# A change to a kernel

A Trainium2 kernel in raw Bass. Each change is traced through the code before it is run; then its result is given, and at the end why.

## The inputs

From the reference program:

~~~python
kernel_name = 'mk_cond_seq_d1_seqx_r8_de44b3'
~~~

The reference program's inputs, by name, type and shape:

~~~text
x: float32 [8, 128, 256]
pos_BxS: int32 [8, 128]
cond_2048: float32 [8, 256]
L0_cond_ln1_w: float32 [256]
L0_cond_ln1_tw: float32 [256, 256]
L0_cond_ln2_w: float32 [256]
L0_cond_ln2_tw: float32 [256, 256]
L0_cond_Wq: float32 [256, 256]
L0_cond_Wk: float32 [32, 256]
L0_cond_Wv: float32 [32, 256]
L0_cond_Wo: float32 [256, 256]
L0_cond_Wg: float32 [1024, 256]
L0_cond_Wu: float32 [1024, 256]
L0_cond_Wd: float32 [256, 1024]
~~~

## The kernel

This version passes the check below. Parts that the changes do not touch are left out, as marked.

~~~python
from contextlib import ExitStack
import numpy as np
import concourse.bass as bass
from concourse import mybir
F32 = mybir.dt.float32
F32R = mybir.dt.float32r
I32 = mybir.dt.int32
ALU = mybir.AluOpType
ACT = mybir.ActivationFunctionType
AX = mybir.AxisListType
P = 128
B, S, D = 8, 128, 256
HEADS, HD = 8, 32
INTER = 1024
EPS = 1e-6
ROPE_BASE = 10000.0
T = B * S
KT = D // P
QKV = HEADS * HD + 2 * HD
NR = HEADS + 1
HALF = HD // 2
PAIRS = B // 2
HT = T // 2
HB = B // 2
IT = INTER // P
WIDE = 512
SCALE = float(np.float32(1.0) / np.sqrt(np.float32(HD)))
TWO_PI = 2.0 * np.pi
def _cut(x, bits):
    e = np.floor(np.log2(x)) - (bits - 1)
# ... lines 31 to 38 stand in the diff
C_COND, C_LN1, C_LN2, C_FREQ = 0, KT * B, KT * B + KT, KT * B + 2 * KT
C_SMALL = C_FREQ + HALF
C_IDENT, C_MASK, C_SEL = 0, P, P + HEADS
# ... lines 42 to 51 stand in the diff
        def sb(name, shape, dt=F32):
            return ctx.enter_context(nc.sbuf_tensor(name, shape, dt))
        def sem(name):
            return ctx.enter_context(nc.semaphore(name))
        small = sb("small", [P, C_SMALL])
        pos_i = sb("pos_i", [P, B], I32)
        const = sb("const", [P, C_CONST])
        x = sb("x", [P, KT, T])
        tw1_s = sb("tw1_s", [P, KT, D])
        tw2_s = sb("tw2_s", [P, KT, D])
        wqkv_s, wqkv_h, wqkv_l = (sb("wqkv_" + n, [P, KT, QKV], d) for n, d in (("s", F32), ("h", F32R), ("l", F32R)))
# ... lines 63 to 65 left out
        ones = sb("ones", [P, P])
        eps = sb("eps", [P, 1])
        sel = sb("sel", [MROWS, 2, P], F32R)
        gain1 = sb("gain1", [P, KT, B])
# ... lines 70 to 73 left out
        square = sb("square", [P, KT, HT])
        square_sum = sb("square_sum", [P, T])
# ... lines 76 to 78 left out
        trig = sb("trig", [P, 2, B, HALF])
        rope_c = sb("rope_c", [P, B, 2, HALF])
        rope_s = sb("rope_s", [P, B, 2, HALF])
        rms_ln = sb("rms_ln", [P, B])
        rstd1 = sb("rstd1", [P, B])
# ... lines 84 to 86 left out
        parts = sb("parts", [P, 2, NR, STACK, HD], F32R)
        v = sb("v", [P, B, HD])
        q_t = sb("q_t", [KD, QK_RING, HEADS, S], F32R)
        k_t = sb("k_t", [KD, QK_RING, S], F32R)
# ... lines 91 to 93 left out
        top_rows = sb("top_rows", [MROWS, 2, HEADS, S], F32R)
        prob = sb("prob", [P, 2, HEADS, S])
# ... lines 96 to 103 left out
        act_h = sb("act_h", [P, 3, WIDE], F32R)
        act_l = sb("act_l", [P, 3, WIDE], F32R)
        def bank(name):
            return ctx.enter_context(nc.psum_tensor(name, [P, WIDE], F32))
        a_ring = [bank(f"a_ring{i}") for i in range(2)]
        v_ring = [bank(f"v_ring{i}") for i in range(2)]
        s_ring = [bank(f"s_ring{i}") for i in range(2)]
# ... lines 111 to 117 stand in the diff
        scale1_done, scale2_done, gain1_ready, gain2_ready = sem("scale1_done"), sem("scale2_done"), sem("gain1_ready"), sem("gain2_ready")
        tab_step = sem("tab_step")
        trig_ready, table_ready = sem("trig_ready"), sem("table_ready")
        sq_ready, sqsum_ready, ss_done, ln1_ready, rstd1_ready = sem("sq_ready"), sem("sqsum_ready"), sem("ss_done"), sem("ln1_ready"), sem("rstd1_ready")
        xg_ready, xh_ready, xl_ready = sem("xg_ready"), sem("xh_ready"), sem("xl_ready")
        xl_late_ready = sem("xl_late_ready")
        wqkvh_ready, wqkvl_ready = sem("wqkvh_ready"), sem("wqkvl_ready")
        wh_ready, wl_ready = sem("wh_ready"), sem("wl_ready")
        qkv_done, qkv_read = sem("qkv_done"), sem("qkv_read")
        rope_step = sem("rope_step")
        turned_ready, hi_ready, lo_ready = sem("turned_ready"), sem("hi_ready"), sem("lo_ready")
        a_full, a_free = sem("a_full"), sem("a_free")
        v_full, v_free = sem("v_full"), sem("v_free")
        top_hi, top_ready, rows_ready, top_t_ready = sem("top_hi"), sem("top_ready"), sem("rows_ready"), sem("top_t_ready")
        s_full, s_free = sem("s_full"), sem("s_free")
        pv_done, sumln_ready, suminv_ready, ctxn_ready, ctxh_ready, ctxl_ready = (
            sem("pv_done"), sem("sumln_ready"), sem("suminv_ready"), sem("ctxn_ready"), sem("ctxh_ready"), sem("ctxl_ready"))
        sq2_ready, sq2sum_ready, rstd2_ready = sem("sq2_ready"), sem("sq2sum_ready"), sem("rstd2_ready")
        h2_ready, h2h_ready, h2l_ready = sem("h2_ready"), sem("h2h_ready"), sem("h2l_ready")
        acth_ready, actl_ready = sem("acth_ready"), sem("actl_ready")
        down_done = sem("down_done")
        y_ready, stored = sem("y_ready"), sem("stored")
        ident = const[:, C_IDENT:C_IDENT + P]
        def toks(b, n=1):
            return slice(b * S, (b + n) * S)
        def half(h):
            return slice(h * HT, (h + 1) * HT)
# ... lines 145 to 170 stand in the diff
        @block.sync
        def _(sp):
# ... lines 173 to 181 stand in the diff
                if n >= W_RING:
                    sp.wait_ge(wl_ready, n - W_RING + 1)
                sp.dma_start(w_s[:, n % W_RING, :], weights[:, n, :]).then_inc(ld_w[n % W_RING], 16)
            od = out_t.rearrange("(k p) n -> p k n", p=P)
            for h in range(2):
                for m in range(KT):
                    sp.wait_ge(y_ready, KT * h + m + 1)
                    sp.dma_start(od[:, m, half(h)], x[:, m, half(h)]).then_inc(stored, 16)
            sp.wait_ge(stored, 16 * 2 * KT)
        @block.tensor
        def _(pe):
            def a_slot(key):
                n = A_AT[key]
                if n >= 2:
                    pe.wait_ge(a_free, n - 1)
                return a_ring[n % 2]
            def v_slot(key):
                n = V_AT[key]
                if n >= 2:
                    pe.wait_ge(v_free, n - 1)
                return v_ring[n % 2]
            def three_pass(dst, pairs, first=True, last=True):
                terms = [t for wh, wl, xh, xl in pairs for t in ((wh, xh), (wh, xl), (wl, xh))]
                for n, (w, d) in enumerate(terms):
                    mm = pe.matmul(dst, w, d, start=first and n == 0, stop=last and n == len(terms) - 1)
                return mm
            def scales(tw, ld, dst, done):
                pe.wait_ge(ld, 16)
                for m in range(KT):
                    for k in range(KT):
                        mm = pe.matmul(dst[:, m * B:(m + 1) * B], tw[:, k, m * P:(m + 1) * P],
                                       small[:, C_COND + k * B:C_COND + (k + 1) * B], start=k == 0, stop=k == KT - 1)
# ... lines 214 to 223 stand in the diff
                terms = [t for k in range(KT) for t in (
                    (norm_h[:, k, toks(b)], wqkv_h[:, k, :]), (norm_l[:, k, toks(b)], wqkv_h[:, k, :]),
                    (norm_h[:, k, toks(b)], wqkv_l[:, k, :]))]
# ... lines 227 to 269 stand in the diff
                    pe.wait_ge(ctxn_ready, b)
                for n, w in enumerate((v[:, b, :], ones[:, 0:HD])):
                    for t in range(KT):
                        for j in range(4):
                            at = n * KT * S + t * S
                            mm = pe.matmul(pv_bank[HD * j:HD * (j + 1), at:at + S], w, prob[:, b % 2, 4 * t + j, :],
                                           start=True, stop=True, tile_position=(0, HD * j))
                mm.then_inc(pv_done, 1)
            def out_project(h):
                pe.wait_ge(wl_ready, 1)
                pe.wait_ge(ctxh_ready, HB * (h + 1))
                pe.wait_ge(ctxl_ready, HB * (h + 1))
                for m in range(KT):
                    dst = v_slot(("wo", h, m))
                    three_pass(dst[:, :], [(w_h[:, 0, k * D + m * P:k * D + (m + 1) * P], w_l[:, 0, k * D + m * P:k * D + (m + 1) * P], ctx_h[:, k, half(h)], ctx_l[:, k, half(h)])
                                           for k in range(KT)]).then_inc(v_full, 1)
            def sum_squares(h):
                pe.wait_ge(sq2sum_ready, h + 1)
                dst = a_slot(("ss", h))
                pe.matmul(dst[:, :], ones[:, :], square_sum[:, half(h)], start=True, stop=True).then_inc(a_full, 1)
            def gate_up(h, i):
                if i == 0:
                    pe.wait_ge(h2h_ready, KT * (h + 1))
                    pe.wait_ge(h2l_ready, KT * (h + 1))
                pe.wait_ge(wl_ready, gate_chunk(i) + 2)
                for slot, key, n, full in ((a_slot, "g", gate_chunk(i), a_full), (v_slot, "u", gate_chunk(i) + 1, v_full)):
                    dst = slot((key, h, i))
                    cols = [slice(k * 2 * P + i % 2 * P, k * 2 * P + i % 2 * P + P) for k in range(KT)]
                    three_pass(dst[:, :], [(w_h[:, n, cols[k]], w_l[:, n, cols[k]], norm_h[:, k, half(h)], norm_l[:, k, half(h)])
                                           for k in range(KT)]).then_inc(full, 1)
            def down(h, i):
                n = h * IT + i
                chunk = gate_chunk(i) + 2
                pe.wait_ge(wl_ready, chunk + 1)
                pe.wait_ge(actl_ready, n + 1)
                if i == 0 and h == 0:
                    pe.wait_ge(s_free, 2 * B)
                if i == 0 and h == 1:
                    pe.wait_ge(y_ready, KT)
                for m in range(KT):
                    r = slice(i % 2 * D + m * P, i % 2 * D + (m + 1) * P)
# ... lines 311 to 366 stand in the diff
        @block.scalar
        def _(act_e):
            act_e.dma_start(pos_i[:, :], pos).then_inc(ld_pos, 16)
            def copy(dst, src):
                return nc.scalar.activation(dst, src, ACT.Copy)
            def cut_x(p):
# ... lines 373 to 379 stand in the diff
            def cut_weight(n):
                act_e.wait_ge(ld_w[n % W_RING], 16 * (n // W_RING + 1))
                copy(w_h[:, n, :], w_s[:, n % W_RING, :]).then_inc(wh_ready, 1)
            def take(key):
# ... lines 384 to 410 stand in the diff
                    act_e.wait_ge(suminv_ready, b)
                nc.scalar.activation(sum_ln[:, :], pv_bank[:, KT * S:2 * KT * S], ACT.Ln).then_inc(sumln_ready, 1)
                act_e.wait_ge(sumln_ready, b + 1)
                if b >= 2:
                    act_e.wait_ge(ctxn_ready, b - 1)
                nc.scalar.activation(sum_inv[:, b % 2, :], sum_ln[:, :], ACT.Exp, scale=-1.0).then_inc(suminv_ready, 1)
            def cut_ctx(b):
                act_e.wait_ge(ctxn_ready, b + 1)
                copy(ctx_h[:, :, toks(b)], ctx_n[:, b % 2, :, :]).then_inc(ctxh_ready, 1)
            def square_x2(h):
                for m in range(KT):
                    act_e.wait_ge(v_free, V_AT[("wo", h, m)] + 1)
                    if h:
                        act_e.wait_ge(sq2sum_ready, h)
                    nc.scalar.activation(square[:, m, :], x[:, m, half(h)], ACT.Square).then_inc(sq2_ready, 1)
            def root2(h):
                src = take(("ss", h))
                if h:
                    act_e.wait_ge(h2_ready, KT * h)
                nc.scalar.activation(rstd2[:, :], src[:, :], ACT.Ln, scale=1.0 / D, bias=eps[:, 0:1]).then_inc(a_free, 1)
                act_e.wait_ge(a_free, A_AT[("ss", h)] + 1)
                nc.scalar.activation(rstd2[:, :], rstd2[:, :], ACT.Exp, scale=-0.5).then_inc(rstd2_ready, 1)
            def cut_h2(h):
                for k in range(KT):
                    act_e.wait_ge(h2_ready, KT * h + k + 1)
                    copy(norm_h[:, k, half(h)], norm[:, k, :]).then_inc(h2h_ready, 1)
            def silu(h, i):
                n = h * IT + i
                src = take(("g", h, i))
# ... lines 440 to 498 stand in the diff
            table = [0]
            def tab(ins):
                table[0] += 1
                ins.then_inc(tab_step, 1)
                dve.wait_ge(tab_step, table[0])
# ... lines 504 to 510 stand in the diff
                dve.wait_ge(done, 1)
                for k in range(KT):
                    ve.tensor_scalar(dst[:, k, :], scale[:, k * B:(k + 1) * B], 1.0, small[:, c_ln + k:c_ln + k + 1],
# ... lines 514 to 524 stand in the diff
                                 ALU.mult).then_inc(xg_ready, 1)
            def rest_x(p):
                r = toks(2 * p, 2)
                dve.wait_ge(xh_ready, p + 1)
                ve.tensor_tensor(norm_l[:, :, r], norm[:, :, toks(2 * (p % 2), 2)], norm_h[:, :, r].bitcast(F32), ALU.subtract).then_inc(xl_ready, 1)
# ... lines 530 to 537 stand in the diff
                src = qkv_bank[:, 0:NR * HD].rearrange("p (h a d) -> p h a d", h=NR, a=2)
                ve.tensor_tensor(by_cos[:, :, :], qkv_bank[:, 0:NR * HD].rearrange("p (h d) -> p h d", h=NR),
                                 rope_c[:, b, :, :].rearrange("p a d -> p (a d)").unsqueeze(1).to_broadcast([P, NR, HD]),
                                 ALU.mult).then_inc(rope_step, 1)
                for a in range(2):
                    ve.tensor_tensor(by_sin[:, :, :].rearrange("p h (a d) -> p h a d", a=2)[:, :, a, :], src[:, :, 1 - a, :],
                                     rope_s[:, b, a, :].unsqueeze(1).to_broadcast([P, NR, HALF]),
                                     ALU.mult).then_inc(rope_step, 1)
                ve.tensor_scalar(v[:, b, :], qkv_bank[:, NR * HD:QKV], rstd1[:, b:b + 1], None, ALU.mult).then_inc(qkv_read, 1)
# ... lines 547 to 577 left out
            def residual1(h):
                for m in range(KT):
                    n = V_AT[("wo", h, m)]
                    dve.wait_ge(v_full, n + 1)
                    ve.tensor_tensor(x[:, m, half(h)], v_ring[n % 2][:, :], x[:, m, half(h)], ALU.add).then_inc(v_free, 1)
            def add_squares2(h):
                dve.wait_ge(sq2_ready, KT * (h + 1))
                ve.tensor_tensor(square_sum[:, half(h)], square[:, 0, :], square[:, 1, :], ALU.add).then_inc(sq2sum_ready, 1)
# ... lines 586 to 598 left out
            def activate(h, i):
# ... lines 600 to 609 left out
                ve.tensor_tensor(act_l[:, n % 3, :], act[:, n % 2, :], act_h[:, n % 3, :].bitcast(F32),
                                 ALU.subtract).then_inc(actl_ready, 1)
            def residual2(h):
                dve.wait_ge(down_done, IT * (h + 1))
                for m in range(KT):
                    ve.tensor_tensor(x[:, m, half(h)], s_ring[m][:, :], x[:, m, half(h)], ALU.add).then_inc(y_ready, 1)
            ve.memset(eps[:, :], EPS).then_inc(eps_ready, 1)
            dve.wait_ge(ld_pos, 16)
            dve.wait_ge(ld_small, 16)
# ... lines 619 to 624 stand in the diff
            dve.wait_ge(table_ready, 1)
            ve.scalar_tensor_tensor(out=angle[:, :, :], in0=angle[:, :, :], scalar=float(np.pi / 2), in1=turns[:, :, :],
                                    op0=ALU.add, op1=ALU.add).then_inc(table_ready, 1)
# ... lines 628 to 672 stand in the diff
        def _(pool):
            gp = nc.gpsimd
            gp.memset(ones[:, :], 1.0).then_inc(ones_ready, 1)
            def rest_weight(n):
                pool.wait_ge(wh_ready, n + 1)
                gp.tensor_tensor(w_l[:, n, :], w_s[:, n % W_RING, :], w_h[:, n, :].bitcast(F32), ALU.subtract).then_inc(wl_ready, 1)
            def add_squares(h):
                pool.wait_ge(sq_ready, h + 1)
                gp.tensor_tensor(square_sum[:, half(h)], square[:, 0, :], square[:, 1, :], ALU.add).then_inc(sqsum_ready, 1)
            def rest_x(p):
                r = toks(2 * p, 2)
                pool.wait_ge(xh_ready, p + 1)
                gp.tensor_tensor(norm_l[:, :, r], norm[:, :, toks(2 * (p % 2), 2)], norm_h[:, :, r].bitcast(F32), ALU.subtract).then_inc(xl_late_ready, 1)
            def rest_turned(b):
                pool.wait_ge(hi_ready, 2 * (b + 1))
                if b >= 2:
                    pool.wait_ge(a_full, A_AT[("q", b - 2, 1)] + 1)
                for heads, lo in ((slice(0, HEADS), 1), (slice(HEADS, NR), 2)):
                    gp.tensor_tensor(parts[:, b % 2, heads, lo, :], turned[:, b % 2, heads, :],
                                     parts[:, b % 2, heads, 0, :].bitcast(F32), ALU.subtract).then_inc(lo_ready, 1)
            def spread_top(p):
                pool.wait_ge(a_free, A_AT[("top", p)] + 1)
                if p >= 2:
                    pool.wait_ge(s_full, 4 * (p - 1))
                gp.tensor_tensor(top_rows[:, p % 2, :, :], top_t[:, p % 2, :].unsqueeze(1).to_broadcast([MROWS, HEADS, S]),
                                 const[0:MROWS, C_MASK:C_MASK + HEADS].unsqueeze(2).to_broadcast([MROWS, HEADS, S]),
                                 ALU.mult).then_inc(rows_ready, 1)
            def rest_ctx(b):
# ... lines 701 to 730 stand in the diff
    from concourse import mybir as _mybir
    from concourse.bass_utils import run_bass_kernel_spmd as _run
    def rows(a):
        a = np.asarray(a)
        return a.reshape(KT, P, -1).transpose(1, 0, 2).reshape(P, -1)
    def turned(a):
        return np.ascontiguousarray(np.asarray(a).T)
    freq = (np.float32(1.0) / np.float32(ROPE_BASE) ** (np.arange(0, HD, 2, dtype=np.float32) / np.float32(HD))).astype(np.float32)
    const = np.zeros((P, C_CONST), np.float32)
    const[:, C_IDENT:C_IDENT + P] = np.eye(P, dtype=np.float32)
# ... lines 741 to 763 left out
    for name, a in arrays.items():
        a = np.ascontiguousarray(a)
        feeds[f"in_{name}"] = a
        args.append(nc.dram_tensor(f"in_{name}", a.shape, _mybir.dt.from_np(a.dtype), kind="ExternalInput").ap())
# ... lines 768 to 771 left out
~~~

## The check

Each version is built for the chip and then run in the instruction-level simulator with its race detector on. The run must end, and the outputs must be finite and agree with the reference within bounds. A version can fail by a data race, a semaphore race, a deadlock, NaN or inf, wrong values, a read of memory that it has not written, or a refusal by the build. The simulator fills memory that was never written with NaN and refuses most reads of bytes that still belong to an earlier tile.

## Change 1, to the kernel above

~~~diff
--- before.py
+++ after.py
@@ -31,8 +31,7 @@
     return float(np.floor(x / 2.0 ** e) * 2.0 ** e)
 PI_1 = _cut(TWO_PI, 9)
 PI_2 = _cut(TWO_PI - PI_1, 9)
-PI_3 = _cut(TWO_PI - PI_1 - PI_2, 9)
-PI_4 = float(np.float32(TWO_PI - PI_1 - PI_2 - PI_3))
+PI_3 = float(np.float32(TWO_PI - PI_1 - PI_2))
 ROUND = 1.5 * 2.0 ** 23
 COARSE = 256.0
 PI_LOW = float(np.nextafter(np.float32(np.pi), np.float32(0)))
@@ -42,10 +41,11 @@
 C_CONST = C_SEL + 2 * P
 CHUNKS = 1 + 3 * (IT // 2)
 W_RING = 6
+WARM_BEFORE, WARM_AFTER = 7, 12
 STACK = 3
 KD = STACK * HD
 QK_RING = 3
-TAB_STEPS = 15
+TAB_STEPS = 13
 MROWS = 2 * 2 * HEADS
 def block_program(nc, smalls, pos, x_t, tw1, tw2, wqkv, weights, consts, out_t):
     with ExitStack() as ctx:
@@ -111,7 +111,7 @@
         qkv_bank = bank("qkv_bank")
         pv_bank = bank("pv_bank")
         ld_small, ld_pos, ld_tw1, ld_tw2 = sem("ld_small"), sem("ld_pos"), sem("ld_tw1"), sem("ld_tw2")
-        ld_x = [sem(f"ld_x{i}") for i in range(2)]
+        ld_x = [sem(f"ld_x{i}") for i in range(PAIRS)]
         ld_wqkv, ld_const = sem("ld_wqkv"), sem("ld_const")
         ld_w = [sem(f"ld_w{i}") for i in range(W_RING)]
         ones_ready, eps_ready, sel_ready = sem("ones_ready"), sem("eps_ready"), sem("sel_ready")
@@ -145,26 +145,32 @@
         def gate_chunk(i):
             return 1 + 3 * (i // 2)
         A_ORDER, V_ORDER = [], []
-        for s in range(B + 1):
+        for s in range(B + 3):
             if s < B:
-                A_ORDER += [("k", s), ("q", s, 0), ("q", s, 1)]
-            if s % 2 == 0 and s >= 2:
+                A_ORDER += [("k", s), ("q", s, 0)]
+            if s == 0:
+                A_ORDER.append(("q", s, 1))
+            if s % 2 == 0 and 2 <= s <= B:
                 A_ORDER.append(("top", s // 2 - 1))
+            if 0 < s < B:
+                A_ORDER.append(("q", s, 1))
+            if s == 7:
+                A_ORDER.append(("ss", 0))
             if s < B:
                 V_ORDER += [("s1", s, 0), ("s1", s, 1)]
             if s == 6:
                 V_ORDER += [("wo", 0, 0), ("wo", 0, 1)]
-        A_ORDER.append(("ss", 0))
-        for i in range(IT):
-            A_ORDER.append(("g", 0, i))
-            V_ORDER.append(("u", 0, i))
-            if i == 1:
-                V_ORDER += [("wo", 1, 0), ("wo", 1, 1)]
-            if i == 3:
-                A_ORDER.append(("ss", 1))
-        for i in range(IT):
-            A_ORDER.append(("g", 1, i))
-            V_ORDER.append(("u", 1, i))
+            if s >= B:
+                A_ORDER.append(("g", 0, s - B))
+                V_ORDER.append(("u", 0, s - B))
+        V_ORDER += [("wo", 1, 0), ("wo", 1, 1)]
+        for h in range(2):
+            for i in range(IT):
+                if h == 1 or i >= 3:
+                    A_ORDER.append(("g", h, i))
+                    V_ORDER.append(("u", h, i))
+                if h == 0 and i == 4:
+                    A_ORDER.append(("ss", 1))
         A_AT = {k: n for n, k in enumerate(A_ORDER)}
         V_AT = {k: n for n, k in enumerate(V_ORDER)}
         block = ctx.enter_context(nc.Block())
@@ -173,9 +179,10 @@
             sp.dma_start(small[:, :], smalls).then_inc(ld_small, 16)
             sp.dma_start(tw1_s[:, :, :], tw1.rearrange("(k p) n -> p k n", p=P)).then_inc(ld_tw1, 16)
             xd = x_t.rearrange("(k p) n -> p k n", p=P)
-            sp.dma_start(x[:, :, half(0)], xd[:, :, half(0)]).then_inc(ld_x[0], 16)
-            sp.dma_start(wqkv_s[:, :, :], wqkv.rearrange("(k p) n -> p k n", p=P)).then_inc(ld_wqkv, 16)
-            sp.dma_start(x[:, :, half(1)], xd[:, :, half(1)]).then_inc(ld_x[1], 16)
+            for p in range(PAIRS):
+                sp.dma_start(x[:, :, toks(2 * p, 2)], xd[:, :, toks(2 * p, 2)]).then_inc(ld_x[p], 16)
+                if p == 0:
+                    sp.dma_start(wqkv_s[:, :, :], wqkv.rearrange("(k p) n -> p k n", p=P)).then_inc(ld_wqkv, 16)
             sp.dma_start(const[:, :], consts).then_inc(ld_const, 16)
             sp.dma_start(tw2_s[:, :, :], tw2.rearrange("(k p) n -> p k n", p=P)).then_inc(ld_tw2, 16)
             for n in range(CHUNKS):
@@ -214,10 +221,10 @@
                 mm.then_inc(done, 1)
             def project(b):
                 pe.wait_ge(xh_ready, b // 2 + 1)
-                if b < HB:
-                    pe.wait_ge(xl_ready, b // 2 + 1)
+                if b < 2:
+                    pe.wait_ge(xl_ready, 1)
                 else:
-                    pe.wait_ge(xl_late_ready, b // 2 - 1)
+                    pe.wait_ge(xl_late_ready, b // 2)
                 if b >= 1:
                     pe.wait_ge(qkv_read, b)
                 dst = qkv_bank[:, 0:QKV]
@@ -227,43 +234,43 @@
                 for n, (w, d) in enumerate(terms):
                     mm = pe.matmul(dst, w, d, start=n == 0, stop=n == len(terms) - 1)
                 mm.then_inc(qkv_done, 1)
-            def turn(b):
+            def turn_key(b):
                 pe.wait_ge(hi_ready, 2 * (b + 1))
                 pe.wait_ge(lo_ready, 2 * (b + 1))
-                src = parts[:, b % 2, :, :, :].rearrange("p h a d -> p h (a d)").bitcast(F32)
                 dst = a_slot(("k", b))
-                pe.transpose(dst[0:KD, 0:S], src[:, HEADS, :], ident).then_inc(a_full, 1)
-                for g in range(2):
-                    dst = a_slot(("q", b, g))
-                    for j in range(4):
-                        mm = pe.transpose(dst[0:KD, j * S:(j + 1) * S], src[:, 4 * g + j, :], ident)
-                    mm.then_inc(a_full, 1)
-            def scores(b):
-                for g in range(2):
-                    pe.wait_ge(a_free, A_AT[("q", b, g)] + 1)
-                    dst = v_slot(("s1", b, g))
-                    for j in range(4):
-                        mm = pe.matmul(dst[:, j * S:(j + 1) * S], q_t[:, b % QK_RING, 4 * g + j, :], k_t[:, b % QK_RING, :],
-                                       start=True, stop=True)
-                    mm.then_inc(v_full, 1)
+                pe.transpose(dst[0:KD, 0:S], parts[:, b % 2, HEADS, :, :].rearrange("p a d -> p (a d)").bitcast(F32),
+                             ident).then_inc(a_full, 1)
+            def turn_queries(b, g):
+                dst = a_slot(("q", b, g))
+                for j in range(4):
+                    mm = pe.transpose(dst[0:KD, j * S:(j + 1) * S],
+                                      parts[:, b % 2, 4 * g + j, :, :].rearrange("p a d -> p (a d)").bitcast(F32), ident)
+                mm.then_inc(a_full, 1)
+            def scores(b, g):
+                pe.wait_ge(a_free, A_AT[("q", b, g)] + 1)
+                dst = v_slot(("s1", b, g))
+                for j in range(4):
+                    mm = pe.matmul(dst[:, j * S:(j + 1) * S], q_t[:, b % QK_RING, 4 * g + j, :], k_t[:, b % QK_RING, :],
+                                   start=True, stop=True)
+                mm.then_inc(v_full, 1)
             def turn_top(p):
                 pe.wait_ge(top_ready, p + 1)
                 dst = a_slot(("top", p))
                 pe.transpose(dst[0:MROWS, 0:S],
                              top_parts[:, p % 2, :, :, :].rearrange("p a b h -> p (a b h)").bitcast(F32),
                              ident).then_inc(a_full, 1)
-            def scores_t(b):
-                pe.wait_ge(rows_ready, b // 2 + 1)
-                for g in range(2):
-                    n = 2 * b + g
-                    if n >= 2:
-                        pe.wait_ge(s_free, n - 1)
-                    dst = s_ring[n % 2][:, :]
-                    heads = slice(4 * g, 4 * g + 4)
-                    pe.matmul(dst, k_t[:, b % QK_RING, :], q_t[:, b % QK_RING, heads, :].rearrange("p h t -> p (h t)"),
-                              start=True, stop=False)
-                    pe.matmul(dst, sel[:, b % 2, :], top_rows[:, b // 2 % 2, heads, :].rearrange("p h t -> p (h t)"),
-                              start=False, stop=True).then_inc(s_full, 1)
+            def scores_t(b, g):
+                if g == 0:
+                    pe.wait_ge(rows_ready, b // 2 + 1)
+                n = 2 * b + g
+                if n >= 2:
+                    pe.wait_ge(s_free, n - 1)
+                dst = s_ring[n % 2][:, :]
+                heads = slice(4 * g, 4 * g + 4)
+                pe.matmul(dst, k_t[:, b % QK_RING, :], q_t[:, b % QK_RING, heads, :].rearrange("p h t -> p (h t)"),
+                          start=True, stop=False)
+                pe.matmul(dst, sel[:, b % 2, :], top_rows[:, b // 2 % 2, heads, :].rearrange("p h t -> p (h t)"),
+                          start=False, stop=True).then_inc(s_full, 1)
             def values(b):
                 pe.wait_ge(s_free, 2 * b + 2)
                 if b >= 1:
@@ -311,56 +318,74 @@
                     mm = three_pass(s_ring[m][:, :], [(w_h[:, chunk, r], w_l[:, chunk, r], act_h[:, n % 3, :], act_l[:, n % 3, :])],
                                     first=i == 0, last=i == IT - 1)
                 mm.then_inc(down_done, 1)
+            def warm_up(n):
+                for _ in range(n):
+                    pe.matmul(s_ring[0][:, 0:P], ones[:, :], ones[:, :], start=True, stop=True)
+            def first_squares(h):
+                pe.wait_ge(sqsum_ready, h + 1)
+                for b in range(HB * h, HB * (h + 1)):
+                    mm = pe.matmul(pv_bank[:, b:b + 1], square_sum[:, toks(b)], ones[:, 0:1], start=True, stop=True)
+                mm.then_inc(ss_done, 1)
+            pe.wait_ge(ones_ready, 1)
+            warm_up(WARM_BEFORE)
             pe.wait_ge(ld_small, 16)
             scales(tw1_s, ld_tw1, pv_bank, scale1_done)
-            pe.wait_ge(wqkvh_ready, 1)
+            warm_up(WARM_AFTER)
+            pe.wait_ge(gain1_ready, KT)
+            first_squares(0)
             pe.wait_ge(wqkvl_ready, 1)
             project(0)
-            pe.wait_ge(ones_ready, 1)
-            pe.wait_ge(sqsum_ready, 2)
-            pe.wait_ge(gain1_ready, KT)
-            for b in range(B):
-                mm = pe.matmul(pv_bank[:, b:b + 1], square_sum[:, toks(b)], ones[:, 0:1], start=True, stop=True)
-            mm.then_inc(ss_done, 1)
             pe.wait_ge(ld_const, 16)
             for s in range(B + 3):
+                pair_turn = s % 2 == 0 and 2 <= s <= B
                 if s < B:
-                    turn(s)
+                    turn_key(s)
+                    turn_queries(s, 0)
                 if s == 0:
+                    turn_queries(s, 1)
                     project(1)
+                    pe.wait_ge(ln1_ready, 1)
+                    first_squares(1)
                 if s == 1:
-                    pe.wait_ge(ln1_ready, 1)
+                    pe.wait_ge(ln1_ready, 2)
                     scales(tw2_s, ld_tw2, pv_bank, scale2_done)
                     pe.wait_ge(gain2_ready, KT)
-                if s % 2 == 0 and 2 <= s:
-                    if s <= B:
-                        turn_top(s // 2 - 1)
-                    if s >= 4:
-                        values(s - 3)
-                if s % 2 == 1 and s >= 3:
-                    scores_t(s - 2)
+                if pair_turn:
+                    turn_top(s // 2 - 1)
+                if s % 2 == 1 and 3 <= s:
+                    scores_t(s - 2, 0)
+                    if s < B:
+                        turn_queries(s, 1)
+                    scores_t(s - 2, 1)
+                elif 0 < s < B:
+                    turn_queries(s, 1)
+                if 3 <= s:
                     values(s - 3)
+                if s == 7:
+                    sum_squares(0)
                 if s < B:
-                    if s == 3:
-                        pe.wait_ge(sel_ready, 1)
-                    scores(s)
+                    scores(s, 0)
                 if s + 2 < B:
                     project(s + 2)
-                if s % 2 == 0 and 2 <= s <= B:
+                if s < B:
+                    scores(s, 1)
+                if pair_turn:
                     if s == 2:
                         pe.wait_ge(sel_ready, 1)
-                    scores_t(s - 2)
+                    scores_t(s - 2, 0)
+                    scores_t(s - 2, 1)
                 if s == 6:
                     out_project(0)
-            sum_squares(0)
+                if s >= B:
+                    gate_up(0, s - B)
+            out_project(1)
             for h in range(2):
                 for i in range(IT):
-                    gate_up(h, i)
+                    if h == 1 or i >= 3:
+                        gate_up(h, i)
                     if i >= 2:
                         down(h, i - 2)
-                    if h == 0 and i == 1:
-                        out_project(1)
-                    if h == 0 and i == 3:
+                    if h == 0 and i == 4:
                         sum_squares(1)
                 down(h, IT - 2)
                 down(h, IT - 1)
@@ -373,7 +398,8 @@
                 act_e.wait_ge(xg_ready, p + 1)
                 copy(norm_h[:, :, toks(2 * p, 2)], norm[:, :, toks(2 * (p % 2), 2)]).then_inc(xh_ready, 1)
             def square_x(h):
-                act_e.wait_ge(ld_x[h], 16)
+                act_e.wait_ge(ld_x[2 * h], 16)
+                act_e.wait_ge(ld_x[2 * h + 1], 16)
                 if h:
                     act_e.wait_ge(sqsum_ready, h)
                 nc.scalar.activation(square[:, :, :], x[:, :, half(h)], ACT.Square).then_inc(sq_ready, 1)
@@ -384,27 +410,27 @@
                 n = A_AT[key]
                 act_e.wait_ge(a_full, n + 1)
                 return a_ring[n % 2]
-            def take_turned(b):
+            def take_key(b):
                 if b >= QK_RING:
                     act_e.wait_ge(s_full, 2 * (b - QK_RING) + 2)
                 src = take(("k", b))
                 copy(k_t[:, b % QK_RING, :], src[0:KD, 0:S]).then_inc(a_free, 1)
-                for g in range(2):
-                    src = take(("q", b, g))
-                    copy(q_t[:, b % QK_RING, 4 * g:4 * g + 4, :], src[0:KD, :].rearrange("p (h t) -> p h t", h=4)).then_inc(a_free, 1)
+            def take_queries(b, g):
+                src = take(("q", b, g))
+                copy(q_t[:, b % QK_RING, 4 * g:4 * g + 4, :],
+                     src[0:KD, :].rearrange("p (h t) -> p h t", h=4)).then_inc(a_free, 1)
             def take_top(p):
                 src = take(("top", p))
                 if p >= 2:
                     act_e.wait_ge(rows_ready, p - 1)
                 nc.scalar.activation(top_t[:, p % 2, :], src[0:MROWS, 0:S], ACT.Copy).then_inc(a_free, 1)
-            def exps(b):
-                if b >= 2:
+            def exps(b, g):
+                if b >= 2 and g == 0:
                     act_e.wait_ge(pv_done, b - 1)
-                for g in range(2):
-                    n = 2 * b + g
-                    act_e.wait_ge(s_full, n + 1)
-                    nc.scalar.activation(prob[:, b % 2, 4 * g:4 * g + 4, :], s_ring[n % 2][:, :].rearrange("p (h t) -> p h t", h=4),
-                                         ACT.Exp, scale=SCALE).then_inc(s_free, 1)
+                n = 2 * b + g
+                act_e.wait_ge(s_full, n + 1)
+                nc.scalar.activation(prob[:, b % 2, 4 * g:4 * g + 4, :], s_ring[n % 2][:, :].rearrange("p (h t) -> p h t", h=4),
+                                     ACT.Exp, scale=SCALE).then_inc(s_free, 1)
             def invert_sums(b):
                 act_e.wait_ge(pv_done, b + 1)
                 if b >= 1:
@@ -440,59 +466,73 @@
                 if n >= 2:
                     act_e.wait_ge(v_free, V_AT[("u",) + divmod(n - 2, IT)] + 1)
                 nc.scalar.activation(gate[:, n % 2, :], src[:, :], ACT.Silu).then_inc(a_free, 1)
+            def root1(h):
+                act_e.wait_ge(ss_done, h + 1)
+                r = slice(HB * h, HB * (h + 1))
+                nc.scalar.activation(rms_ln[:, r], pv_bank[:, r], ACT.Ln, scale=1.0 / D, bias=eps[:, 0:1]).then_inc(ln1_ready, 1)
+                act_e.wait_ge(ln1_ready, h + 1)
+                nc.scalar.activation(rstd1[:, r], rms_ln[:, r], ACT.Exp, scale=-0.5).then_inc(rstd1_ready, 1)
+            def cut_weights(n):
+                for i in range(n):
+                    if chunk[0] < CHUNKS:
+                        cut_weight(chunk[0])
+                        chunk[0] += 1
+            nc.scalar.preload_act_table_set("natural_log_exp_and_others")
+            act_e.wait_ge(eps_ready, 1)
+            square_x(0)
+            cut_x(0)
+            act_e.wait_ge(ld_wqkv, 16)
+            copy(wqkv_h[:, :, :], wqkv_s[:, :, :]).then_inc(wqkvh_ready, 1)
+            root1(0)
             act_e.wait_ge(tab_step, TAB_STEPS)
             nc.scalar.activation(trig[:, :, :, :], wrap[:, :, :, :], ACT.Sin).then_inc(trig_ready, 1)
             nc.scalar.preload_act_table_set("natural_log_exp_and_others")
-            cut_x(0)
-            act_e.wait_ge(ld_wqkv, 16)
-            copy(wqkv_h[:, :, :], wqkv_s[:, :, :]).then_inc(wqkvh_ready, 1)
-            square_x(0)
             cut_x(1)
             square_x(1)
-            act_e.wait_ge(ss_done, 1)
-            act_e.wait_ge(eps_ready, 1)
-            nc.scalar.activation(rms_ln[:, :], pv_bank[:, 0:B], ACT.Ln, scale=1.0 / D, bias=eps[:, 0:1]).then_inc(ln1_ready, 1)
-            act_e.wait_ge(ln1_ready, 1)
-            nc.scalar.activation(rstd1[:, :], rms_ln[:, :], ACT.Exp, scale=-0.5).then_inc(rstd1_ready, 1)
-            cut_x(2)
-            cut_x(3)
-            act_e.wait_ge(ld_const, 16)
-            copy(sel[:, :, :], const[0:MROWS, C_SEL:C_SEL + 2 * P].rearrange("p (b n) -> p b n", b=2)).then_inc(sel_ready, 1)
-            chunk = 0
+            chunk = [0]
             for s in range(B + 3):
                 if s < B:
-                    take_turned(s)
-                if s % 2 == 0 and 2 <= s:
-                    if s <= B:
-                        take_top(s // 2 - 1)
-                    if s >= 4:
-                        invert_sums(s - 3)
-                        cut_ctx(s - 3)
-                    if s <= B:
-                        exps(s - 2)
+                    take_key(s)
+                    take_queries(s, 0)
+                if s == 0:
+                    take_queries(s, 1)
+                    root1(1)
+                    cut_x(2)
+                    act_e.wait_ge(ld_const, 16)
+                    copy(sel[:, :, :], const[0:MROWS, C_SEL:C_SEL + 2 * P].rearrange("p (b n) -> p b n", b=2)).then_inc(sel_ready, 1)
+                if s == 1:
+                    cut_x(3)
+                if s % 2 == 0 and 2 <= s <= B:
+                    take_top(s // 2 - 1)
                 if s % 2 == 1 and s >= 3:
-                    exps(s - 2)
+                    exps(s - 2, 0)
+                    if s < B:
+                        take_queries(s, 1)
+                    exps(s - 2, 1)
+                elif 0 < s < B:
+                    take_queries(s, 1)
+                if s == 7:
+                    square_x2(0)
+                    root2(0)
+                if s >= 3:
                     invert_sums(s - 3)
                     cut_ctx(s - 3)
-                for _ in range(2):
-                    if chunk < CHUNKS:
-                        cut_weight(chunk)
-                        chunk += 1
-                if s == 7:
-                    square_x2(0)
-            assert chunk == CHUNKS
-            root2(0)
-            cut_h2(0)
-            for i in range(IT):
-                silu(0, i)
-                if i == 2:
-                    square_x2(1)
-                if i == 3:
-                    root2(1)
-                if i == 4:
-                    cut_h2(1)
-            for i in range(IT):
-                silu(1, i)
+                if s == 8:
+                    cut_h2(0)
+                if s < 7:
+                    cut_weights(2)
+                if s % 2 == 0 and 2 <= s <= B:
+                    exps(s - 2, 0)
+                    exps(s - 2, 1)
+            assert chunk[0] == CHUNKS
+            for h in range(2):
+                for i in range(IT):
+                    silu(h, i)
+                    if h == 0 and i == 2:
+                        square_x2(1)
+                    if h == 0 and i == 4:
+                        root2(1)
+                        cut_h2(1)
         @block.vector
         def _(dve):
             ve = nc.vector
@@ -504,7 +544,7 @@
             def reduce_turns(count_scale, unit):
                 tab(ve.tensor_scalar(turns[:, :, :], angle[:, :, :], count_scale, ROUND, ALU.mult, ALU.add))
                 tab(ve.tensor_scalar(turns[:, :, :], turns[:, :, :], -ROUND, None, ALU.add))
-                for part in (PI_1, PI_2, PI_3, PI_4):
+                for part in (PI_1, PI_2, PI_3):
                     tab(ve.scalar_tensor_tensor(out=angle[:, :, :], in0=turns[:, :, :], scalar=-part * unit,
                                                 in1=angle[:, :, :], op0=ALU.mult, op1=ALU.add))
             def gain(scale, c_ln, dst, done, ready):
@@ -514,11 +554,11 @@
                                      ALU.add, ALU.mult).then_inc(ready, 1)
             def gain_x(p):
                 r = toks(2 * p, 2)
-                dve.wait_ge(ld_x[p // 2], 16)
+                dve.wait_ge(ld_x[p], 16)
                 dve.wait_ge(gain1_ready, KT)
                 if p >= 2:
                     dve.wait_ge(xh_ready, p - 1)
-                    dve.wait_ge(xl_ready, p - 1)
+                    (dve.wait_ge(xl_ready, 1) if p == 2 else dve.wait_ge(xl_late_ready, 1))
                 ve.tensor_tensor(norm[:, :, toks(2 * (p % 2), 2)].rearrange("p k (b t) -> p k b t", b=2),
                                  x[:, :, r].rearrange("p k (b t) -> p k b t", b=2),
                                  gain1[:, :, 2 * p:2 * p + 2].unsqueeze(3).to_broadcast([P, KT, 2, S]),
@@ -530,8 +570,6 @@
             def rotate(b):
                 s = b % 2
                 dve.wait_ge(qkv_done, b + 1)
-                if b == 0:
-                    dve.wait_ge(table_ready, 3)
                 if b >= 2:
                     dve.wait_ge(lo_ready, 2 * (b - 1))
                     dve.wait_ge(a_full, A_AT[("q", b - 2, 1)] + 1)
@@ -619,6 +657,13 @@
             tab(ve.tensor_tensor(angle[:, :, :], pos_i[:, :].unsqueeze(2).to_broadcast([P, B, HALF]),
                                  small[:, C_FREQ:C_FREQ + HALF].unsqueeze(1).to_broadcast([P, B, HALF]), ALU.mult))
             reduce_turns(1.0 / (TWO_PI * COARSE), COARSE)
+            gain(pv_bank, C_LN1, gain1, scale1_done, gain1_ready)
+            gain_x(0)
+            dve.wait_ge(sq_ready, 1)
+            ve.tensor_tensor(square_sum[:, half(0)], square[:, 0, :], square[:, 1, :], ALU.add).then_inc(sqsum_ready, 1)
+            rest_x(0)
+            dve.wait_ge(wqkvh_ready, 1)
+            ve.tensor_tensor(wqkv_l[:, :, :], wqkv_s[:, :, :], wqkv_h[:, :, :].bitcast(F32), ALU.subtract).then_inc(wqkvl_ready, 1)
             reduce_turns(1.0 / TWO_PI, 1.0)
             tab(ve.tensor_scalar(wrap[:, 0, :, :], angle[:, :, :], PI_LOW, -PI_LOW, ALU.min, ALU.max))
             ve.tensor_scalar(turns[:, :, :], angle[:, :, :], float(np.pi / 2), -TWO_PI, ALU.is_gt, ALU.mult).then_inc(table_ready, 1)
@@ -628,45 +673,49 @@
             dve.wait_ge(table_ready, 2)
             tab(ve.tensor_scalar(wrap[:, 1, :, :], angle[:, :, :], PI_LOW, -PI_LOW, ALU.min, ALU.max))
             assert table[0] == TAB_STEPS
-            gain(pv_bank, C_LN1, gain1, scale1_done, gain1_ready)
-            gain_x(0)
             gain_x(1)
-            rest_x(0)
-            rest_x(1)
+            def tables(h):
+                dve.wait_ge(trig_ready, 1)
+                dve.wait_ge(rstd1_ready, h + 1)
+                bs = slice(HB * h, HB * (h + 1))
+                rs = rstd1[:, bs].unsqueeze(2).to_broadcast([P, HB, HALF])
+                for a in range(2):
+                    ve.tensor_tensor(rope_c[:, bs, a, :], trig[:, 1, bs, :], rs, ALU.mult)
+                ve.tensor_tensor(rope_s[:, bs, 1, :], trig[:, 0, bs, :], rs, ALU.mult).then_inc(table_ready, 1)
+                dve.wait_ge(table_ready, 3 + 2 * h)
+                ve.tensor_scalar(rope_s[:, bs, 0, :], rope_s[:, bs, 1, :], -1.0, None, ALU.mult).then_inc(table_ready, 1)
+                dve.wait_ge(table_ready, 4 + 2 * h)
+            tables(0)
+            rotate(0)
             gain_x(2)
-            gain_x(3)
-            dve.wait_ge(trig_ready, 1)
-            dve.wait_ge(rstd1_ready, 1)
-            rs = rstd1[:, :].unsqueeze(2).to_broadcast([P, B, HALF])
-            for a in range(2):
-                ve.tensor_tensor(rope_c[:, :, a, :], trig[:, 1, :, :], rs, ALU.mult)
-            ve.tensor_tensor(rope_s[:, :, 1, :], trig[:, 0, :, :], rs, ALU.mult).then_inc(table_ready, 1)
-            dve.wait_ge(table_ready, 3)
-            ve.tensor_scalar(rope_s[:, :, 0, :], rope_s[:, :, 1, :], -1.0, None, ALU.mult).then_inc(table_ready, 1)
-            dve.wait_ge(table_ready, 4)
-            rotate(0)
             for s in range(B + 3):
                 if s + 1 < B:
                     rotate(s + 1)
+                if s == 0:
+                    gain_x(3)
                 if s == 1:
+                    tables(1)
                     gain(pv_bank, C_LN2, gain2, scale2_done, gain2_ready)
-                if s >= 3 and s - 3 < B:
+                if s == 7:
+                    add_squares2(0)
+                if s >= 3:
                     norm_ctx(s - 3)
+                if s == 8:
+                    scale_h2(0)
                 if s < B:
                     maxima(s)
                 if s == 6:
                     residual1(0)
-                if s == 7:
-                    add_squares2(0)
-            scale_h2(0)
+                if s >= B:
+                    activate(0, s - B)
+            residual1(1)
             for h in range(2):
                 for i in range(IT):
-                    activate(h, i)
-                    if h == 0 and i == 1:
-                        residual1(1)
-                    if h == 0 and i == 2:
+                    if h == 1 or i >= 3:
+                        activate(h, i)
+                    if h == 0 and i == 3:
                         add_squares2(1)
-                    if h == 0 and i == 3:
+                    if h == 0 and i == 4:
                         scale_h2(1)
                 residual2(h)
         @block.gpsimd
@@ -701,30 +750,25 @@
                 pool.wait_ge(ctxh_ready, b + 1)
                 gp.tensor_tensor(ctx_l[:, :, toks(b)], ctx_n[:, b % 2, :, :], ctx_h[:, :, toks(b)].bitcast(F32),
                                  ALU.subtract).then_inc(ctxl_ready, 1)
-            pool.wait_ge(wqkvh_ready, 1)
-            gp.tensor_tensor(wqkv_l[:, :, :], wqkv_s[:, :, :], wqkv_h[:, :, :].bitcast(F32), ALU.subtract).then_inc(wqkvl_ready, 1)
-            add_squares(0)
+            rest_x(1)
             add_squares(1)
-            rest_turned(0)
-            rest_x(2)
-            pool.wait_ge(ld_const, 16)
             chunk = 0
-            for s in range(B + 3):
+            for s in range(-1, B + 3):
                 if s + 1 < B:
                     rest_turned(s + 1)
-                if s == 0:
-                    rest_x(3)
+                if s in (0, 1):
+                    rest_x(s + 2)
+                if s == 1:
+                    pool.wait_ge(ld_const, 16)
                 if s % 2 == 0 and 2 <= s <= B:
                     spread_top(s // 2 - 1)
-                if s >= 3 and s - 3 < B:
+                if s >= 3:
                     rest_ctx(s - 3)
                 for _ in range(2 if s >= 1 else 0):
                     if chunk < CHUNKS:
                         rest_weight(chunk)
                         chunk += 1
-            while chunk < CHUNKS:
-                rest_weight(chunk)
-                chunk += 1
+            assert chunk == CHUNKS
 def kernel(x, pos_BxS, cond_2048, L0_cond_ln1_w, L0_cond_ln1_tw, L0_cond_ln2_w, L0_cond_ln2_tw,
            L0_cond_Wq, L0_cond_Wk, L0_cond_Wv, L0_cond_Wo, L0_cond_Wg, L0_cond_Wu, L0_cond_Wd):
     import concourse.bacc as _bacc
~~~

### Trace

**Step 1. Inventory of the diff.**
- Constants: `PI_3` takes the remainder and `PI_4` goes; `TAB_STEPS` 15 to 13; `WARM_BEFORE`, `WARM_AFTER` are new.
- `ld_x` grows from 2 to `PAIRS` = 4 semaphores, with four x loads.
- `A_ORDER`/`V_ORDER`: `("q", s, 1)` moves, `("ss", 0)` moves to s = 7, gate/up 0..2 of half 0 move to s = 8..10.
- PE: `project` waits, split `turn_key`/`turn_queries`, split `scores`/`scores_t`, `warm_up` on `s_ring[0]`, `first_squares` on `pv_bank`, and `gate_up(0, s - B)` inside the s loop.
- ACT: split takes and exps, `root1(h)`, a new order of cuts, `cut_h2(0)` at s = 8, and a `silu` loop after the s loop.
- DVE: first square sum, `wqkv_l`, `tables(h)`, `scale_h2(0)` at s = 8, `activate(0, s - B)` in the s loop.
- Pool: `rest_x(1)`, `rest_x(2)`, `rest_x(3)` on `xl_late_ready`, `add_squares(1)`, and a loop from -1.

**Step 2. Table steps.** The tabs are 1 for angle, (2 + 3) twice, `wrap[:, 0]` and `wrap[:, 1]`: 1 + 10 + 2 = 13. The old count was 1 + 12 + 2 = 15. Both agree with their constants. The last part of two pi is a rounded fp32 remainder, small after two 9-bit parts, so there is no visible loss of value.

**Step 3. Does `warm_up` disturb a bank in use?** It writes `s_ring[0][:, 0:P]` from `ones` after `pe.wait_ge(ones_ready, 1)`. The first reader of that bank is `exps(0, 0)`, behind `s_full` 1, which `scores_t(0, 0)` raises after `start=True` on the same PE. The Trainium skill's PSUM page says matmuls complete in program order. Closed.

**Step 4. Who owns `pv_bank` at the start?** `scales` writes it and DVE `gain` reads it; PE waits `gain1_ready` = 2 before `first_squares(0)` writes columns 0..3. `root1(0)` waits `ss_done` 1 and raises `ln1_ready` to 1; PE waits for 1 before writing columns 4..7. `root1(1)` raises `ln1_ready` to 2, for which the second `scales` waits. `start=True` clears bits, not data, and no sum is open. No two engines meet in the bank.

**Step 5. Can two engines both meet a wait on `sqsum_ready`?** DVE gives the first increment and Pool the second. Pool waits `sq_ready` 2, and ACT's `square_x(1)` waits `sqsum_ready` 1 first. The order is DVE 1, ACT, Pool 2, so `first_squares(0)` can be released only by DVE.

**Step 6. The norm slots.** `gain_x(2)` reuses slot 0 after `xh_ready` 1 and `xl_ready` 1. `gain_x(3)` reuses slot 1 after `xh_ready` 2 and `xl_late_ready` 1, which Pool's `rest_x(1)` raises. `project(2)` needs `xl_late_ready` 1, `project(4)` 2, `project(6)` 3. All match the pair numbers.

**Step 7. Does the startup cycle close on itself?** `tables(0)` needs `rstd1_ready` 1, from `root1(0)`, from `first_squares(0)`, from DVE's sum, which comes before `tables(0)` on DVE. Sin needs `tab_step` 13, whose tabs also come before `tables(0)`. `gain_x(1)` precedes it too, so ACT's `cut_x(1)` and `square_x(1)` proceed. `first_squares(1)` at PE s = 0 then gets `sqsum_ready` 2. `table_ready` runs 1, 2, then 3, 4 for h = 0 and 5, 6 for h = 1, as `3 + 2 * h` and `4 + 2 * h` expect.

**Step 8. Order of the A ring.** PE at s = 2 issues k2, q20, top0, q21; ACT takes the same order and `A_ORDER` lists it. At s = 3 both interleave: `scores_t(1, 0)`, q31, `scores_t(1, 1)` against `exps(1, 0)`, q31, `exps(1, 1)`. `scores_t(1, 0)` is n = 2 and waits `s_free` 1, from `exps(0, 0)` at ACT's s = 2. At s = 7 the order is k7, q70, q71, ss0 on PE and ACT alike. `square_x2(0)` on ACT precedes `add_squares2(0)` on DVE, then `sum_squares(0)`, then `root2(0)`; no wait points backwards.

**Step 9. Weight chunks.** `CHUNKS` = 1 + 3·4 = 13. ACT cuts two per step for s = 0..6, covering 13. Pool does two per step from s = 1, reaching 13 at s = 7. ACT's chunk 12 at s = 6 needs its reload after `wl_ready` 7, reached on Pool at s = 4. This moves.

**Step 10. The tail of the s loop: where does `silu(0, 0)` stand relative to `activate(0, 0)`?** PE calls `gate_up(0, s - B)` for s = 8, 9, 10. DVE calls `activate(0, s - B)` for the same s and later skips `i < 3` of half 0. On ACT the s loop holds `invert_sums`, `cut_ctx`, `cut_h2(0)`, `exps` and no `silu`. All sixteen calls come after it: `for h in range(2): for i in range(IT): silu(h, i)`.

DVE by hand:
- s = 8: `norm_ctx(5)`, `scale_h2(0)`, `activate(0, 0)`.
- s = 9: `norm_ctx(6)`, `activate(0, 1)`.
- s = 10: `norm_ctx(7)`, `activate(0, 2)`.

ACT by hand:
- s = 8: `take_top(3)`, `invert_sums(5)`, `cut_ctx(5)`, `cut_h2(0)`, `exps(6, 0)`, `exps(6, 1)`.
- s = 9: `exps(7, 0)`, `exps(7, 1)`, `invert_sums(6)`, `cut_ctx(6)`.
- s = 10: `invert_sums(7)`, `cut_ctx(7)`; only then `silu(0, 0)`.

`cut_ctx(6)` starts with `act_e.wait_ge(ctxn_ready, 7)`. `ctx_n` for b = 6 comes from `norm_ctx(6)`, called only on DVE at s = 9, behind `activate(0, 0)`. The latter combines the `gate` tile, written only by `silu(0, 0)`, with the up product. `silu(0, 0)` stands behind `cut_ctx(6)` on ACT. The ring is DVE `activate(0, 0)` → ACT `silu(0, 0)` → ACT `cut_ctx(6)` → DVE `norm_ctx(6)` → DVE `activate(0, 0)`.

**Step 11. Could `activate(0, 0)` run without waiting for the gate?** Its opening lines are left out. The `gate` product has no other writer, and the kernel that passes under a race detector must order that read after `silu`; the diff leaves the body of `activate` alone. The wait therefore sits in `activate` or is met there. The waits lie in each engine's own program, so no timing frees them.

**Step 12. Is anything else stopped earlier?** `cut_h2(0)` at ACT s = 8 needs `h2_ready`, from `scale_h2(0)`, before `activate(0, 0)` on DVE, so it passes. PE passes `values(6)` with `ctxn_ready` 6 and both early gate slots, since `g01` reuses the slot of top3, already taken. At s = 10 `values(7)` waits `ctxn_ready` 7 and joins the stall. `norm` and `norm_h` reuse at s = 8 is behind all projections, through `qkv_done` 8 on DVE and `a_full` on ACT.

**Step 13. Weighing.** The startup, ring and semaphore changes close in the printed lines. The one fault is the placement of `silu(0, 0)` after ACT's whole s loop while DVE consumes its result at s = 8. It holds on every schedule, and no earlier race or unwritten read was found. The hidden head of `activate` is the only reservation. The forecast is a hang with `ctxn_ready` stuck at 6.

Verdict before the run: it deadlocks (chance of passing: 4 in 100).

### Result

The version deadlocked.

~~~text
DeadlockException: Deadlock detected!
simulate(): machine quiescent with 46 timeline(s) still parked — deadlock:
  core 0 I-1264: parked on SemWait { wait: SyncWait { sync_type: semaphore, id: 158, ant_name: Some("ctxn_ready"), wait_mode: sem_ge_imm, wait_value: Some(7), wait_reg: None }, receive_overhead_ns: 8 }
  core 0 I-1601: parked on SemWait { wait: SyncWait { sync_type: semaphore, id: 146, ant_name: Some("a_free"), wait_mode: sem_ge_imm, wait_value: Some(30), wait_reg: None }, receive_overhead_ns: 7 }
  core 0 I-1848: parked on SemWait { wait: SyncWait { sync_type: semaphore, id: 159, ant_name: Some("ctxh_ready"), wait_mode: sem_ge_imm, wait_value: Some(7), wait_reg: None }, receive_overhead_ns: 35 }
  core 0 I-660: parked on SemWait { wait: SyncWait { sync_type: semaphore, id: 158, ant_name: Some("ctxn_ready"), wait_mode: sem_ge_imm, wait_value: Some(7), wait_reg: None }, receive_overhead_ns: 29 }
[cut]
~~~

## Trying a fix

Step 10 found this ring. The `a_free` wait for 30 fits the likely gate wait of `activate(0, 0)`: its key has index 29, and `silu(0, 0)` raises the count. The waits for `ctxn_ready` 7 and `ctxh_ready` 7 are the stalled attention side. The message is cut.

~~~diff
--- before.py
+++ after.py
@@ -525,8 +525,11 @@
                     exps(s - 2, 0)
                     exps(s - 2, 1)
+                if s >= B:
+                    silu(0, s - B)
             assert chunk[0] == CHUNKS
             for h in range(2):
                 for i in range(IT):
-                    silu(h, i)
+                    if h == 1 or i >= 3:
+                        silu(h, i)
                     if h == 0 and i == 2:
                         square_x2(1)
~~~

ACT now takes g00, g01 and g02 at the end of steps 8, 9 and 10, as PE fills them and DVE uses them; the guard keeps sixteen calls in `A_ORDER`. `silu(0, 0)` precedes `cut_ctx(6)`, so `norm_ctx(6)` can follow `activate(0, 0)`. `silu(0, 2)` needs only the first `v_free`. `square_x2(1)` stays after the loop and `residual1(1)`. Silu now alternates with Ln and Exp, which rests on placed table loads; the left-out heads and the hidden tail remain risks. Chance of passing: 88 in 100.

The patched version passed the check.

The run confirms that taking the three gate products inside ACT's s loop ends the hang, with values in bounds and no race reported; it was not run on a chip. The patch cures the fault and gives up nothing of the change. The passing run also agrees with the reading of `activate`, which the forecast had to guess from left-out lines. One forecast claim is loose as written: `silu(0, 2)` waits for `V_AT[("u",) + divmod(n - 2, IT)] + 1`, which is `v_free` 19, the release of the first up product and not a count of 1.

## Why change 1 failed

The deciding rule comes from the code: each engine's waits stand in its own program order, and a ring of such waits opens on no schedule. Before the change both `activate` and `silu` stood after the s loops, so every `norm_ctx` came before the first gate product was needed. A chip would hang too, since the Trainium skill's page on debugging hangs names unsatisfiable semaphore waits as a cause; this was not run.

The trace in hindsight. The forecast was right. Step 10 decided it, by laying the DVE and ACT orders of s = 8 to 10 side by side. Step 11 rested on the left-out head of `activate`; the `a_free` 30 wait in the message, and the pass once `silu(0, 0)` stood earlier, settle that doubt. The closings of steps 2 to 9 are consistent with the patched version, which keeps those parts, as far as the simulator shows.

To carry over. When a consumer is moved into an earlier loop step on one engine, check that its producer on the other engine does not stand behind a wait for something the consumer's engine issues only later.
